# A change to a kernel

A Trainium2 kernel in raw Bass. Each change is traced through the code before it is run; then its result is given, and at the end why.

## The inputs

From the reference program:

~~~python
kernel_name = 'mk_macaron_d2_jaxref_r8_b773a1'
~~~

The reference program's inputs, by name, type and shape:

~~~text
L0_attn_x: float32 [8, 512, 256]
L0_attn_Wq: float32 [256, 256]
L0_attn_bq: float32 [256]
L0_attn_Wk: float32 [256, 256]
L0_attn_bk: float32 [256]
L0_attn_Wv: float32 [256, 256]
L0_attn_bv: float32 [256]
L0_attn_Wo: float32 [256, 256]
L0_attn_bo: float32 [256]
L0_ffn_gate_w: float32 [16, 256]
L0_ffn_sgate_w: float32 [1, 256]
L0_ffn_w13: float32 [16, 352, 256]
L0_ffn_w2: float32 [16, 256, 176]
L0_ffn_shared_gate_up_w: float32 [1408, 256]
L0_ffn_shared_down_w: float32 [256, 704]
L1_attn_S_n: float32 [2, 256]
L1_attn_W_Q: float32 [256, 256]
L1_attn_hh_b: float32 [256]
L1_attn_gn_weight: float32 [256]
L1_attn_gn_bias: float32 [256]
L1_ffn_W: float32 [256, 256]
L1_ffn_b: float32 [256]
L1_ffn_lora_A: float32 [8, 16, 256]
L1_ffn_lora_B: float32 [8, 256, 16]
L1_ffn_gate_w: float32 [8, 256]
L1_ffn_gate_b: float32 [8]
~~~

## The kernel

This version passes the check below. Parts that the changes do not touch are left out, as marked.

~~~python
from contextlib import ExitStack
import concourse.bass as bass
import numpy as np
from concourse import mybir
# ... lines 5 to 10 stand in the diff
P = 128
B, T, E = 8, 512, 256
TILES = T // P
KT = E // P
NE, TOPK = 16, 4
# ... lines 16 to 21 stand in the diff
ROWS = STACK + 3
LE, LK, R = 8, 2, 16
LR = LE * R
LCOLS = E + LR + LE
RD = 64
G, GC = 32, 8
# ... lines 28 to 30 left out
class Chain:
    def __init__(self, eng, sem, per, need):
        self.eng, self.sem, self.per, self.need = eng, sem, per, need
    def start(self, it):
        self.it, self.n = it, 0
    def step(self, ins, stand=None):
        self.n += 1
        ins.then_inc(self.sem, 1)
# ... lines 39 to 45 stand in the diff
        def sem(name):
            return ctx.enter_context(nc.semaphore(name))
        X = sb("X", [P, B * TILES, E])
        w13 = sb("w13", [P, KT, UNITS * 2 * I])
        w2 = sb("w2", [P, 2, UNITS * E])
# ... lines 51 to 61 left out
        bmix = sb("bmix", [P, E])
        gnw = sb("gnw", [P, E])
        gnb = sb("gnb", [P, E])
        ident = sb("ident", [P, P])
# ... lines 66 to 72 stand in the diff
        mhalf = sb("mhalf", [P, G * TILES])
        stats = sb("stats", [P, TILES, 6])
        mv = sb("mv", [P, B * TILES, 2])
        mvb = sb("mvb", [P, TILES, 2])
        veps = sb("veps", [P, TILES])
# ... lines 78 to 89 stand in the diff
            if dt != F32:
                ap = ap.bitcast(dt)
            if len(shape) == 3:
                ap = ap.rearrange("p (a b) -> p a b", b=shape[2])
            if len(shape) == 4:
# ... lines 95 to 105 stand in the diff
        counted = []
        def sems(ph, names):
            made = {n: sem(f"{ph}_{n}") for n in names.split()}
# ... lines 109 to 118 stand in the diff
            eng.wait_ge(sem, n + 1)
        def stand(eng, sem, n):
            need(eng, sem, n)
            eng.sem_inc(s_stood, 1)
        def each_batch(eng):
            return eng.Fori(0, B)
        def ln_vector(v, s, b, with_stats=True):
            if with_stats:
                for j in range(TILES):
                    v.bn_stats(stats[:, j, :], X[:, b * TILES + j, :]).then_inc(s["stats"], 1)
                stand(v, s["stats"], (b + 1) * TILES)
                for j in range(TILES):
                    v.bn_aggr(mvb[:, j, :], stats[:, j, :]).then_inc(s["aggr"], 1)
                need(v, s["aggr"], (b + 1) * TILES)
                v.tensor_copy(mv[:, bass.ds(b * TILES, TILES), :], mvb[:, :, :]).then_inc(s["mv"], 1)
                need(v, s["rstd"], b + 1)
            need(v, s["xt"], b)
            for j in range(TILES):
                t = b * TILES + j
                v.tensor_scalar(xn[:, j, :], X[:, t, :], mv[:, t, 0:1], rstd[:, bass.ds(t, 1)],
                                ALU.subtract, ALU.mult).then_inc(s["xn"], 1)
        def ln_gpsimd(g, s, b):
# ... lines 141 to 143 left out
            g.tensor_tensor(rstd[:, bass.ds(b * TILES, TILES)], veps[:, :], mhalf[:, 0:TILES], ALU.pow).then_inc(s["rstd"], 1)
        def ln_tensor(t, s, b):
            need(t, s["xn"], (b + 1) * TILES)
            need(t, s["xnT"], b * KT)
            for k in range(KT):
                for j in range(TILES):
                    m = t.transpose(bank[k][:, j * P:(j + 1) * P], xn[:, j, k * P:(k + 1) * P], ident[:, :])
            m.then_inc(s["xt"], 1)
        def ln_scalar(a, s, b, natural=False):
            need(a, s["xt"], b + 1)
            need(a, s["prev"], b)
            for k in range(KT):
                if natural:
                    dst = xnT[:, k, :].rearrange("p (h t o) -> p h o t", h=2, o=2)
                    src = bank[k][:, :].rearrange("p (h o t) -> p h o t", h=2, o=2)
                else:
                    dst, src = xnT[:, k, :], bank[k][:, :]
                a.activation(dst, src, ACT.Copy).then_inc(s["xnT"], 1)
        used[0] = 0
        lg = part([P, TILES, NE + 1])
        lgs = part([P, TILES, NE])
        top8 = part([P, TILES, 8])
# ... lines 166 to 177 stand in the diff
                ln_tensor(t, s, b)
                need(t, s["xnT"], (b + 1) * KT)
                need(t, s["lg"], b)
                for j in range(TILES):
                    for k in range(KT):
# ... lines 183 to 199 stand in the diff
                need(v, s["prev"], b + 1)
                v.tensor_copy(lg[:, :, :], psL).then_inc(s["lg"], 1)
                stand(v, s["lg"], b + 1)
                for j in range(TILES):
                    ins = v.max(top8[:, j, :], lg[:, j, 0:NE])
                ch.step(ins, stand)
                for j in range(TILES):
# ... lines 207 to 307 stand in the diff
        qk = part([P, 2 * H, D])
        rc = part([P, 2 * H, D])
        rs = part([P, 2 * H, D])
        V = part([P, TILES, H, D + 1])
# ... lines 312 to 532 left out
        used[0] = 0
# ... lines 534 to 543 left out
        gT = part([LR, T])
        def lora_tensor(t, s):
            with each_batch(t) as b:
                ln_tensor(t, s, b)
                need(t, s["xnT"], (b + 1) * KT)
                need(t, s["x"], b * TILES)
                for j in range(TILES):
                    for k in range(KT):
                        m = t.matmul(bank[2 + j][:, 0:LCOLS], xnT[:, k, j * P:(j + 1) * P], wl[:, k, :],
                                     start=(k == 0), stop=(k == KT - 1))
                    m.then_inc(s["up"], 1)
                need(t, s["gated"], b + 1)
                for j in range(TILES):
                    m = t.transpose(bank[6][:, j * P:(j + 1) * P], gxa[:, j, :], ident[:, :])
                m.then_inc(s["tr"], 1)
                need(t, s["gT"], b + 1)
                for j in range(TILES):
                    m = t.matmul(bank[2 + j][:, 0:E], gT[:, j * P:(j + 1) * P], wlb[:, :], start=False, stop=True,
                                 skip_group_check=True)
                    m.then_inc(s["lora"], 1)
        def lora_scalar(a, s):
            with each_batch(a) as b:
                need(a, s["xt"], b + 1)
                need(a, s["up"], b * TILES)
                for k in range(KT):
                    a.activation(xnT[:, k, :], bank[k][:, :], ACT.Copy).then_inc(s["xnT"], 1)
                need(a, s["lg"], b + 1)
                a.activation(lex[:, :, :], ldiff[:, :, :], ACT.Exp).then_inc(s["ex"], 1)
                need(a, s["tr"], b + 1)
                a.activation(gT[:, :], bank[6][:, :], ACT.Copy).then_inc(s["gT"], 1)
        def lora_gpsimd(g, s):
            with each_batch(g) as b:
                ln_gpsimd(g, s, b)
        def lora_vector(v, s):
            ch = Chain(v, s["chain"], 11, need)
            with each_batch(v) as b:
# ... lines 580 to 582 left out
                for j in range(TILES):
                    ins = v.tensor_tensor(llg[:, j, :], bank[2 + j][:, E + LR:LCOLS], bgate[:, :], ALU.add)
                ch.step(ins, stand)
                for j in range(TILES):
                    ins = v.max(ltop[:, j, :], llg[:, j, :])
                ch.step(ins)
                v.tensor_tensor(ldiff[:, :, :], ltop[:, :, 1:2], ltop[:, :, 0:1], ALU.subtract).then_inc(s["lg"], 1)
                for j in range(TILES):
                    ins = v.max_index(lidx[:, j, :], ltop[:, j, :], llg[:, j, :])
                ch.step(ins)
# ... lines 593 to 599 stand in the diff
                ch.step(v.tensor_tensor(lgw[:, :, 1:2], lex[:, :, :], lgw[:, :, 0:1], ALU.mult))
                ch.step(v.tensor_tensor(loh[:, :, :, :], loh[:, :, :, :],
                                        lgw[:, :, :].unsqueeze(3).to_broadcast([P, TILES, LK, LE]), ALU.mult))
                ch.step(v.tensor_reduce(lgm[:, :, :], loh[:, :, :, :].rearrange("p j k e -> p j e k"), AX_X, ALU.add))
                for j in range(TILES):
                    ins = v.tensor_tensor(gxa[:, j, :].rearrange("p (e r) -> p e r", r=R),
                                          bank[2 + j][:, E:E + LR].rearrange("p (e r) -> p e r", r=R),
                                          lgm[:, j, :].unsqueeze(2).to_broadcast([P, LE, R]), ALU.mult)
                ins.then_inc(s["gated"], 1)
                for j in range(TILES):
                    ins = v.tensor_tensor(X[:, b * TILES + j, :], X[:, b * TILES + j, :], blh[:, :], ALU.add)
                ch.step(ins)
                for j in range(TILES):
                    t = b * TILES + j
                    need(v, s["lora"], t + 1)
                    v.scalar_tensor_tensor(out=X[:, t, :], in0=bank[2 + j][:, 0:E], scalar=0.5, in1=X[:, t, :],
                                           op0=ALU.mult, op1=ALU.add).then_inc(s["x"], 1)
                ch.end()
        used[0] = 0
# ... lines 619 to 656 left out
        def mix_vector(v):
            s = mi
            ch = Chain(v, s["chain"], 14, need)
            with each_batch(v) as b:
# ... lines 661 to 682 left out
                wide = [P, TILES * G, GC]
# ... lines 684 to 694 left out
                for c in range(KT):
                    for hf in range(2):
                        x = X[:, b * TILES + 2 * c + hf, :]
                        src = bank[6 + c][:, hf * E:(hf + 1) * E].rearrange("p (o t) -> p t o", o=2)
                        ins = v.tensor_tensor(x.rearrange("p (t o) -> p t o", o=2), x.rearrange("p (t o) -> p t o", o=2), src,
                                              ALU.add)
                    ins.then_inc(s["x"], 1)
                need(v, s["x"], (b + 1) * KT)
                ch.end()
# ... lines 704 to 727 stand in the diff
                sp.dma_start(o[b], X[:, bass.ds(b * TILES, TILES), :].rearrange("p (h o) e -> p h (o e)", o=2)).then_inc(s_out, 16)
# ... lines 729 to 734 stand in the diff
                g.dma_start(dst, d[name]).then_inc(s_w["const"], 16)
            g.dma_start(rope_a[:, :, :, :], d["rope_a"].rearrange("p (n s c) -> p n s c", n=TILES, s=2)).then_inc(s_w["const"], 16)
            g.dma_start(rope_m[:, :, :, :], d["rope_m"].rearrange("p (n s c) -> p n s c", n=TILES, s=2)).then_inc(s_w["const"], 16)
            for dst, name in BIASES:
                n = d[name].shape[0]
                g.dma_start(dst, d[name].rearrange("(a n) -> a n", a=1).to_broadcast([P, n])).then_inc(s_w["const"], 16)
            for dst, name in WEIGHTS:
                g.dma_start(dst[:, :, :], d[name].rearrange("(k p) n -> p k n", p=P)).then_inc(s_w["const"], 16)
# ... lines 743 to 803 stand in the diff
            v.wait_ge(s_w["x"], 16 * B)
            def close(ph, sem_x, n):
                need(v, sem_x, n)
# ... lines 807 to 816 stand in the diff
                elif ph == "mx":
# ... lines 818 to 832 stand in the diff
        cos = np.repeat(np.cos(ang), 2, -1)
        sin = np.stack([-np.sin(ang), np.sin(ang)], -1).reshape(cos.shape)
        return np.stack([cos, sin], -2).astype(np.float32)
    p, n = np.arange(P)[:, None], np.arange(TILES)[None, :]
# ... lines 837 to 839 left out
def kernel(**inputs):
# ... lines 841 to 862 left out
    nc = _bacc.Bacc("TRN2", target_bir_lowering=False, num_devices=1)
    arrays, d = {}, {}
    for name, v in host.items():
# ... lines 866 to 871 stand in the diff
~~~

## The check

Each version is built for the chip and then run in the instruction-level simulator with its race detector on. The run must end, and the outputs must be finite and agree with the reference within bounds. A version can fail by a data race, a semaphore race, a deadlock, NaN or inf, wrong values, a read of memory that it has not written, or a refusal by the build. The simulator fills memory that was never written with NaN and refuses most reads of bytes that still belong to an earlier tile.

## Change 1, to the kernel above

~~~diff
--- before.py
+++ after.py
@@ -5,6 +5,7 @@
 F32 = mybir.dt.float32
 BF16 = mybir.dt.bfloat16
 U32 = mybir.dt.uint32
+I32 = mybir.dt.int32
 ALU = mybir.AluOpType
 ACT = mybir.ActivationFunctionType
 AX_X = mybir.AxisListType.X
@@ -16,6 +17,7 @@
 I = 176
 SH = 704 // I
 UNITS = NE + SH
+SLOT_TILES = B * T * TOPK // P + NE
 HK = I // 2
 H, D = 16, 16
 STACK = 6 * D
@@ -39,7 +41,7 @@
         (stand or self.need)(self.eng, self.sem, self.it * self.per + self.n)
     def end(self):
         assert self.n == self.per, self.n
-def build(nc, d, out):
+def build(nc, d, XS, YS, out):
     with ExitStack() as ctx:
         def sb(name, shape, dt=F32):
             return ctx.enter_context(nc.sbuf_tensor(name, shape, dt))[(slice(None),) * len(shape)]
@@ -66,7 +68,10 @@
         identb = sb("identb", [P, P], BF16)
         mask_qk = sb("mask_qk", [P, P], BF16)
         mask_kq = sb("mask_kq", [P, P], BF16)
-        iota16 = sb("iota16", [P, NE])
+        iota = sb("iota", [P, SLOT_TILES])
+        tri = sb("tri", [P, P], BF16)
+        ones = sb("ones", [P, P], BF16)
+        zeros = sb("zeros", [P, E])
         rope_a = sb("rope_a", [P, TILES, 2, D])
         rope_m = sb("rope_m", [P, TILES, 2, RD])
         epsc = sb("epsc", [P, G * TILES])
@@ -78,12 +83,11 @@
         rstd = sb("rstd", [P, B * TILES])
         xn = sb("xn", [P, TILES, E])
         xnT = sb("xnT", [P, KT, T])
-        ffn_coef = sb("ffn_coef", [P, B * TILES, UNITS])
         work = sb("work", [P, WORK])
         used = [0]
         def part(shape, dt=F32):
             n = int(np.prod(shape[1:]))
-            words = n if dt in (F32, U32) else (n + 1) // 2
+            words = n if dt in (F32, U32, I32) else (n + 1) // 2
             ap = work[0:shape[0], used[0]:used[0] + words]
             used[0] += words
             assert used[0] <= WORK, used[0]
@@ -95,11 +99,13 @@
                 ap = ap.rearrange("p (a b c) -> p a b c", b=shape[2], c=shape[3])
             return ap
         bank = [ctx.enter_context(nc.psum_tensor(f"bank{i}", [P, 512], F32))[:, :] for i in range(8)]
-        s_w = {n: sem(f"s_{n}") for n in ("x", "const", "ffn")}
+        s_w = {n: sem(f"s_{n}") for n in ("x", "const", "ffn", "slots")}
         s_init = sem("s_init")
         s_out = sem("s_out")
         s_pool = sem("s_pool")
         s_go = sem("s_go")
+        s_zero = sem("s_zero")
+        s_again = sem("s_again")
         s_stood = sem("s_stood")
         PHASES = ("f0", "at", "f1", "l0", "mx", "l1")
         done = {p: sem(f"done_{p}") for p in PHASES}
@@ -109,10 +115,12 @@
             counted.extend(made.values())
             return made
         PREP = "stats aggr mv veps rstd xn xt xnT prev"
-        ro = {p: sems(p + "r", PREP + " logits lg chain ex") for p in ("f0", "f1")}
-        un = {p: sems(p + "u", "xn xt xnT up act hid tr hT down acc") for p in ("f0", "f1")}
+        mo = sems("mo", PREP + " logits lg chain ex member count ichain ready sxn sfree scat gidx gat0 gat1 comb cchain "
+                  "u_xn u_xt u_xnT u_up u_act u_hid u_tr u_hT u_down u_acc "
+                  "ld0 ld1 ld2 ld3 r_tx r_xT r_up r_act r_hid r_tr r_hT r_down r_ys st0 st1 st2 st3")
+        software = (mo["scat"], mo["gat0"], mo["gat1"])
         at = sems("at", PREP + " qk v qkb vb rot_c chain split tr qkT s mx m3 m3T m3s maxrow st pexp pv osb on onT oT wo tmp x")
-        lo = {p: sems(p, PREP + " up lg chain ex gated tr gT lora x") for p in ("l0", "l1")}
+        lo = sems("lo", PREP + " up lg chain ex gated tr gT lora x")
         mi = sems("mx", PREP + " up chain th ve rs tr x")
         block = ctx.enter_context(nc.Block())
         def need(eng, sem, n):
@@ -166,12 +174,38 @@
         idx8 = part([P, TILES, 8], U32)
         idxf = part([P, TILES, 8])
         ex = part([P, TILES, NE + 1])
+        exk = part([P, TILES, TOPK])
         den = part([P, TILES])
         rden = part([P, TILES])
         onehot = part([P, TILES, TOPK, NE])
+        chosen = part([P, B * TILES * TOPK, NE], BF16)
+        chosen4 = chosen.rearrange("p (t k) e -> p t k e", k=TOPK)
+        member = part([P, B * TILES, NE], BF16)
+        wk = part([P, B * TILES, TOPK])
+        wsh = part([P, B * TILES])
+        slot = part([P, B * TILES * TOPK], U32)
+        slots16 = part([P, 2, TILES * TOPK], U32)
+        tile_e = part([P, SLOT_TILES], I32)
+        ntile = part([P, 2, NE])
+        ntile_i = part([P, NE], I32)
         sg = part([P, 2, I])
         hid = part([P, 2, I])
         hT = part([HK, 2, 2 * P])
+        xT = part([P, 2, 2 * P])
+        region_a = used[0]
+        big = part([P, SLOT_TILES * NE])
+        region_a_end = used[0]
+        used[0] = region_a
+        xs = part([P, 4, E])
+        ys = part([P, 4, E])
+        used[0] = region_a_end
+        region_b = used[0]
+        tot = part([P, 2, B * TILES, NE])
+        pos = part([P, B * TILES, NE])
+        used[0] = region_b
+        xsc = part([P, 2, TILES, E])
+        used[0] = region_b
+        got = part([P, 2, TOPK, E])
         psL = bank[2][:, 0:TILES * 32].rearrange("p (j c) -> p j c", c=32)[:, :, 0:NE + 1]
         def router_tensor(t, s):
             with each_batch(t) as b:
@@ -183,17 +217,22 @@
                         m = t.matmul(bank[2][:, j * 32:j * 32 + NE + 1], xnT[:, k, j * P:(j + 1) * P],
                                      gates_w[:, k, :], start=(k == 0), stop=(k == KT - 1))
                 m.then_inc(s["prev"], 1)
+            need(t, s["member"], 1)
+            members = member.rearrange("p t e -> p (t e)")
+            t.matmul(bank[3][:, :], tri[:, :], members, start=True, stop=True)
+            t.matmul(bank[4][:, :], ones[:, :], members, start=True, stop=True).then_inc(s["count"], 1)
         def router_scalar(a, s):
             with each_batch(a) as b:
                 ln_scalar(a, s, b)
                 need(a, s["logits"], b + 1)
-                a.activation(ex[:, :, 0:NE], lgs[:, :, :], ACT.Exp).then_inc(s["ex"], 1)
+                a.activation(ex[:, :, 0:NE], lgs[:, :, :], ACT.Exp)
+                a.activation(exk[:, :, :], idxf[:, :, 0:TOPK], ACT.Exp)
                 a.activation(ex[:, :, NE:NE + 1], lg[:, :, NE:NE + 1], ACT.Exp, scale=-1.0).then_inc(s["ex"], 1)
         def router_gpsimd(g, s):
             with each_batch(g) as b:
                 ln_gpsimd(g, s, b)
         def router_vector(v, s):
-            ch = Chain(v, s["chain"], 12, need)
+            ch = Chain(v, s["chain"], 10, need)
             with each_batch(v) as b:
                 ch.start(b)
                 ln_vector(v, s, b)
@@ -207,101 +246,317 @@
                     ins = v.max_index(idx8[:, j, :], top8[:, j, :], lg[:, j, 0:NE])
                 ch.step(ins)
                 ch.step(v.tensor_copy(idxf[:, :, :], idx8[:, :, :]))
+                ch.step(v.tensor_tensor(
+                    chosen4[:, bass.ds(b * TILES, TILES), :, :],
+                    idxf[:, :, 0:TOPK].unsqueeze(3).to_broadcast([P, TILES, TOPK, NE]),
+                    iota[:, 0:NE].unsqueeze(1).unsqueeze(1).to_broadcast([P, TILES, TOPK, NE]), ALU.is_equal))
+                v.tensor_reduce(member[:, bass.ds(b * TILES, TILES), :],
+                                chosen4[:, bass.ds(b * TILES, TILES), :, :].rearrange("p j k e -> p j e k"), AX_X, ALU.max)
                 v.tensor_tensor(lgs[:, :, :], lg[:, :, 0:NE], top8[:, :, 0:1].to_broadcast([P, TILES, NE]),
+                                ALU.subtract)
+                v.tensor_tensor(idxf[:, :, 0:TOPK], top8[:, :, 0:TOPK], top8[:, :, 0:1].to_broadcast([P, TILES, TOPK]),
                                 ALU.subtract).then_inc(s["logits"], 1)
-                ch.step(v.tensor_tensor(
-                    onehot[:, :, :, :], idxf[:, :, 0:TOPK].unsqueeze(3).to_broadcast([P, TILES, TOPK, NE]),
-                    iota16[:, :].unsqueeze(1).unsqueeze(1).to_broadcast([P, TILES, TOPK, NE]), ALU.is_equal))
-                need(v, s["ex"], 2 * b + 2)
+                need(v, s["ex"], b + 1)
                 ch.step(v.tensor_reduce(den[:, :], ex[:, :, 0:NE], AX_X, ALU.add))
                 ch.step(v.reciprocal(rden[:, :], den[:, :]))
                 ch.step(v.tensor_scalar(rden[:, :], rden[:, :], 0.5, None, ALU.mult))
-                ch.step(v.tensor_tensor(lgs[:, :, :], ex[:, :, 0:NE],
-                                        rden[:, :].unsqueeze(2).to_broadcast([P, TILES, NE]), ALU.mult))
-                ch.step(v.tensor_tensor(onehot[:, :, :, :], onehot[:, :, :, :],
-                                        lgs[:, :, :].unsqueeze(2).to_broadcast([P, TILES, TOPK, NE]), ALU.mult))
-                v.tensor_reduce(ffn_coef[:, bass.ds(b * TILES, TILES), 0:NE],
-                                onehot[:, :, :, :].rearrange("p j k e -> p j e k"), AX_X, ALU.add)
+                v.tensor_tensor(wk[:, bass.ds(b * TILES, TILES), :], exk[:, :, :],
+                                rden[:, :].unsqueeze(2).to_broadcast([P, TILES, TOPK]), ALU.mult)
                 ch.step(v.tensor_scalar(den[:, :], ex[:, :, NE], 2.0, 2.0, ALU.mult, ALU.add))
                 ch.step(v.reciprocal(rden[:, :], den[:, :]))
-                ch.step(v.tensor_copy(ffn_coef[:, bass.ds(b * TILES, TILES), NE:UNITS],
-                                      rden[:, :].unsqueeze(2).to_broadcast([P, TILES, SH])))
+                ch.step(v.tensor_copy(wsh[:, bass.ds(b * TILES, TILES)], rden[:, :]))
                 ch.end()
+            v.tensor_copy(den[:, :], rden[:, :]).then_inc(s["member"], 1)
+            c = Chain(v, s["ichain"], 24, need)
+            c.start(0)
+            need(v, s["count"], 1)
+            c.step(v.tensor_copy(tot[:, 0].rearrange("p t e -> p (t e)"), bank[4][:, :]))
+            src, n = 0, 1
+            while n < B * TILES:
+                v.tensor_copy(tot[:, 1 - src, 0:n, :], tot[:, src, 0:n, :])
+                c.step(v.tensor_tensor(tot[:, 1 - src, n:, :], tot[:, src, n:, :], tot[:, src, 0:B * TILES - n, :], ALU.add))
+                src, n = 1 - src, 2 * n
+            flat = tot[:, 1 - src].rearrange("p t e -> p (t e)")
+            c.step(v.tensor_tensor(flat, tot[:, src].rearrange("p t e -> p (t e)"), bank[4][:, :], ALU.subtract))
+            c.step(v.tensor_tensor(pos.rearrange("p t e -> p (t e)"), flat, bank[3][:, :], ALU.add))
+            c.step(v.tensor_scalar(ntile_i[:, :], tot[:, src, B * TILES - 1, :], 1.0 / P,
+                                   (P - 1.0) / P - 0.5 + 0.5 / P, ALU.mult, ALU.add))
+            c.step(v.tensor_copy(ntile[:, 0, :], ntile_i[:, :]))
+            e_src, n = 0, 1
+            while n < NE:
+                v.tensor_copy(ntile[:, 1 - e_src, 0:n], ntile[:, e_src, 0:n])
+                c.step(v.tensor_tensor(ntile[:, 1 - e_src, n:], ntile[:, e_src, n:], ntile[:, e_src, 0:NE - n], ALU.add))
+                e_src, n = 1 - e_src, 2 * n
+            ends = ntile[:, e_src, :]
+            starts = ntile[:, 1 - e_src, :]
+            c.step(v.tensor_copy(starts, ntile_i[:, :]))
+            c.step(v.tensor_tensor(starts, ends, starts, ALU.subtract))
+            c.step(v.tensor_scalar(starts, starts, float(P), None, ALU.mult))
+            c.step(v.tensor_tensor(pos[:, :, :], pos[:, :, :], starts.unsqueeze(1).to_broadcast([P, B * TILES, NE]), ALU.add))
+            picked = big[:, 0:B * TILES * TOPK * NE].rearrange("p (t k e) -> p t k e", k=TOPK, e=NE)
+            c.step(v.tensor_tensor(picked, chosen4[:, :, :, :], pos[:, :, :].unsqueeze(2).to_broadcast([P, B * TILES, TOPK, NE]),
+                                   ALU.mult))
+            slotf = tot[:, 0].rearrange("p t e -> p (t e)")[:, 0:B * TILES * TOPK]
+            c.step(v.tensor_reduce(slotf, big[:, 0:B * TILES * TOPK * NE].rearrange("p (a e) -> p a e", e=NE), AX_X, ALU.add))
+            c.step(v.tensor_copy(slot[:, :], slotf))
+            table = big[0:1, :].rearrange("p (i e) -> p i e", e=NE)
+            wide = [1, SLOT_TILES, NE]
+            c.step(v.tensor_tensor(table, iota[0:1, :].unsqueeze(2).to_broadcast(wide), ends[0:1].unsqueeze(1).to_broadcast(wide),
+                                   ALU.is_ge))
+            tef = pos.rearrange("p t e -> p (t e)")[0:1, 0:SLOT_TILES]
+            c.step(v.tensor_reduce(tef, table, AX_X, ALU.add))
+            c.step(v.tensor_scalar(tile_e[0:1, :], tef, float(NE - 1), None, ALU.min))
+            c.end()
+            v.tensor_copy(den[:, :], rden[:, :]).then_inc(s["ready"], 1)
         AHEAD = 2
-        def unit_up(t, s, u, j, e):
-            need(t, s["hid"], u + 1)
+        NU = SH * TILES
+        HALF = B // 2
+        def shared_tensor(t, s, b):
+            need(t, s["u_xn"], (b + 1) * TILES)
+            need(t, s["u_xnT"], b * KT)
             for k in range(KT):
-                m = t.matmul(bank[2 + j % 2][:, 0:2 * I], xnT[:, k, j * P:(j + 1) * P],
-                             w13[:, k, bass.ds(e * (2 * I), 2 * I)], start=(k == 0), stop=(k == KT - 1))
-            m.then_inc(s["up"], 1)
-        def unit_tr(t, s, u, j):
-            need(t, s["hid"], u + 1 + AHEAD)
-            need(t, s["hT"], u + 1)
-            for c in range(2):
-                m = t.transpose(bank[4 + j % 2][0:HK, c * P:(c + 1) * P], hid[:, j % 2, c * HK:(c + 1) * HK],
-                                ident[:, :])
-            m.then_inc(s["tr"], 1)
-        def unit_down(t, s, u, j, e):
-            need(t, s["hT"], u + 1 + AHEAD)
-            need(t, s["acc"], u + 1)
-            for c in range(2):
-                m = t.matmul(bank[6 + j % 2][:, 0:E], hT[:, j % 2, c * P:(c + 1) * P],
-                             w2[0:HK, c, bass.ds(e * E, E)], start=(c == 0), stop=(c == 1))
-            m.then_inc(s["down"], 1)
-        def units_tensor(t, s):
-            with each_batch(t) as b:
-                ln_tensor(t, s, b)
-                stand(t, s["xnT"], (b + 1) * KT)
-                with t.Fori(0, UNITS) as e:
-                    u = (b * UNITS + e) * TILES
-                    for j in range(TILES + 2):
-                        if j < TILES:
-                            unit_up(t, s, u + j, j, e)
-                        if 1 <= j <= TILES:
-                            unit_tr(t, s, u + j - 1, j - 1)
-                        if j >= 2:
-                            unit_down(t, s, u + j - 2, j - 2, e)
-        def units_scalar(a, s):
-            a.sem_inc(s["hT"], AHEAD)
-            with each_batch(a) as b:
-                need(a, s["xt"], b + 1)
-                need(a, s["up"], b * UNITS * TILES)
+                for j in range(TILES):
+                    m = t.transpose(bank[k][:, j * P:(j + 1) * P], xn[:, j, k * P:(k + 1) * P], ident[:, :])
+            m.then_inc(s["u_xt"], 1)
+            need(t, s["u_xnT"], (b + 1) * KT)
+            for q in range(NU + 2):
+                if q < NU:
+                    e, j = NE + q // TILES, q % TILES
+                    need(t, s["u_hid"], b * NU + q + 1)
+                    for k in range(KT):
+                        m = t.matmul(bank[2 + q % 2][:, 0:2 * I], xnT[:, k, j * P:(j + 1) * P],
+                                     w13[:, k, e * 2 * I:(e + 1) * 2 * I], start=(k == 0), stop=(k == KT - 1))
+                    m.then_inc(s["u_up"], 1)
+                if 1 <= q <= NU:
+                    i = q - 1
+                    need(t, s["u_hid"], b * NU + i + 1 + AHEAD)
+                    need(t, s["u_hT"], b * NU + i + 1)
+                    for c in range(2):
+                        m = t.transpose(bank[4 + i % 2][0:HK, c * P:(c + 1) * P], hid[:, i % 2, c * HK:(c + 1) * HK], ident[:, :])
+                    m.then_inc(s["u_tr"], 1)
+                if q >= 2:
+                    i = q - 2
+                    e = NE + i // TILES
+                    need(t, s["u_hT"], b * NU + i + 1 + AHEAD)
+                    need(t, s["u_acc"], b * NU + i + 1)
+                    for c in range(2):
+                        m = t.matmul(bank[6 + i % 2][:, 0:E], hT[:, i % 2, c * P:(c + 1) * P], w2[0:HK, c, e * E:(e + 1) * E],
+                                     start=(c == 0), stop=(c == 1))
+                    m.then_inc(s["u_down"], 1)
+        def shared_scalar(a, s, b):
+            need(a, s["u_xt"], b + 1)
+            need(a, s["u_up"], b * NU)
+            for k in range(KT):
+                a.activation(xnT[:, k, :], bank[k][:, :], ACT.Copy).then_inc(s["u_xnT"], 1)
+            for q in range(NU + 1):
+                if q < NU:
+                    need(a, s["u_up"], b * NU + q + 1)
+                    need(a, s["u_hid"], b * NU + q + 1)
+                    a.activation(sg[:, q % 2, :], bank[2 + q % 2][:, 0:I], ACT.Silu).then_inc(s["u_act"], 1)
+                if q >= 1:
+                    i = q - 1
+                    need(a, s["u_tr"], b * NU + i + 1 + AHEAD)
+                    need(a, s["u_down"], b * NU + i + 1)
+                    a.activation(hT[:, i % 2, :], bank[4 + i % 2][0:HK, 0:2 * P], ACT.Copy).then_inc(s["u_hT"], 1)
+        def shared_vector(v, s, b, between):
+            need(v, s["u_xt"], b)
+            for j in range(TILES):
+                t = b * TILES + j
+                v.tensor_scalar(xn[:, j, :], X[:, t, :], mv[:, t, 0:1], rstd[:, bass.ds(t, 1)],
+                                ALU.subtract, ALU.mult).then_inc(s["u_xn"], 1)
+            for q in range(NU + 2):
+                if q < NU:
+                    need(v, s["u_act"], b * NU + q + 1)
+                    need(v, s["u_tr"], b * NU + q + 1)
+                    v.scalar_tensor_tensor(out=hid[:, q % 2, :], in0=sg[:, q % 2, :], scalar=wsh[:, bass.ds(b * TILES + q % TILES, 1)],
+                                           in1=bank[2 + q % 2][:, I:2 * I], op0=ALU.mult, op1=ALU.mult).then_inc(s["u_hid"], 1)
+                if q >= 2:
+                    i = q - 2
+                    t = b * TILES + i % TILES
+                    need(v, s["u_down"], b * NU + i + 1 + AHEAD)
+                    v.tensor_tensor(X[:, t, :], X[:, t, :], bank[6 + i % 2][:, 0:E], ALU.add).then_inc(s["u_acc"], 1)
+                    between(i)
+        def scatter_vector(v, s, b, h):
+            need(v, s["sfree"], b + 1)
+            v.tensor_copy(slots16[:, h, :], slot[:, bass.ds(b * TILES * TOPK, TILES * TOPK)])
+            for j in range(TILES):
+                t = b * TILES + j
+                ins = v.tensor_scalar(xsc[:, h, j, :], X[:, t, :], mv[:, t, 0:1], rstd[:, bass.ds(t, 1)], ALU.subtract, ALU.mult)
+            ins.then_inc(s["sxn"], 1)
+        def scatter_gpsimd(g, s, b, h):
+            need(g, s["sxn"], b + 1)
+            g.sem_inc(s_stood, 1)
+            for j in range(TILES):
+                for k in range(TOPK):
+                    c = j * TOPK + k
+                    g.indirect_dma_start(XS[:, :], bass.IndirectOffsetOnAxis(slots16[:, h, c:c + 1], 0),
+                                         xsc[:, h, j, :], None).then_inc(s["scat"], 16)
+            g.wait_ge(s["scat"], (b + 1) * TILES * TOPK * 16)
+            g.sem_inc(s["sfree"], 1)
+        def gather_gpsimd(g, s, tile, q):
+            need(g, s["comb"], tile + 1)
+            g.sem_inc(s_stood, 1)
+            for k in range(TOPK):
+                c = (q % (2 * TILES)) * TOPK + k
+                idx = slots16.rearrange("p a c -> p (a c)")[:, c:c + 1]
+                g.indirect_dma_start(got[:, q % 2, k, :], None, YS[:, :], bass.IndirectOffsetOnAxis(idx, 0)).then_inc(s[f"gat{q % 2}"], 16)
+        def combine_vector(v, s, ch, i, q):
+            tile = i * 2 * TILES + q
+            need(v, s["u_acc"], (i + HALF) * NU + 2 * q + 2 + AHEAD)
+            v.wait_ge(s[f"gat{q % 2}"], (i * TILES + q // 2 + 1) * TOPK * 16)
+            for k in range(TOPK):
+                ins = v.scalar_tensor_tensor(out=X[:, tile, :], in0=got[:, q % 2, k, :], scalar=wk[:, tile, k:k + 1],
+                                             in1=X[:, tile, :], op0=ALU.mult, op1=ALU.add)
+                if k < TOPK - 1:
+                    ch.step(ins)
+            ins.then_inc(s["comb"], 1)
+            need(v, s["comb"], tile + 1 + AHEAD)
+        UNROLL = 4
+        def routed(eng, step):
+            for r in range(UNROLL):
+                step(0, r, lambda lag, r=r: 0 <= r - lag)
+            with eng.Fori(1, SLOT_TILES // UNROLL - 1) as n:
+                for r in range(UNROLL):
+                    step(n, r, lambda lag: True)
+            for r in range(UNROLL + 2):
+                n = SLOT_TILES // UNROLL - 1
+                step(n, r, lambda lag, r=r: r - lag < UNROLL)
+        def expert_of(t, i):
+            return t.value_load(tile_e[0:1, bass.ds(i, 1)], min_val=0, max_val=NE - 1)
+        def routed_tensor(t, s):
+            def turn(n, r):
+                i = n * UNROLL + r
+                need(t, s[f"ld{r % UNROLL}"], 16 * (n + r // UNROLL + 1))
+                need(t, s["r_xT"], i + 1)
                 for k in range(KT):
-                    a.activation(xnT[:, k, :], bank[k][:, :], ACT.Copy).then_inc(s["xnT"], 1)
-                with a.Fori(0, UNITS) as e:
-                    u = (b * UNITS + e) * TILES
-                    for j in range(TILES + 1):
-                        if j < TILES:
-                            need(a, s["up"], u + j + 1)
-                            need(a, s["hid"], u + j + 1)
-                            a.activation(sg[:, j % 2, :], bank[2 + j % 2][:, 0:I], ACT.Silu).then_inc(s["act"], 1)
-                        if j >= 1:
-                            i = j - 1
-                            need(a, s["tr"], u + i + 1 + AHEAD)
-                            need(a, s["down"], u + i + 1)
-                            a.activation(hT[:, i % 2, :], bank[4 + i % 2][0:HK, 0:2 * P], ACT.Copy).then_inc(s["hT"], 1)
-        def units_vector(v, s):
-            v.sem_inc(s["hid"], AHEAD)
-            v.sem_inc(s["acc"], AHEAD)
-            v.sem_inc(s["tr"], AHEAD)
-            v.sem_inc(s["down"], AHEAD)
-            with each_batch(v) as b:
-                ln_vector(v, s, b, with_stats=False)
-                with v.Fori(0, UNITS) as e:
-                    u = (b * UNITS + e) * TILES
-                    for j in range(TILES + 2):
-                        if j < TILES:
-                            need(v, s["act"], u + j + 1)
-                            need(v, s["tr"], u + j + 1)
-                            v.scalar_tensor_tensor(out=hid[:, j % 2, :], in0=sg[:, j % 2, :],
-                                                   scalar=ffn_coef[:, b * TILES + j, bass.ds(e, 1)],
-                                                   in1=bank[2 + j % 2][:, I:2 * I],
-                                                   op0=ALU.mult, op1=ALU.mult).then_inc(s["hid"], 1)
-                        if j >= 2:
-                            i = j - 2
-                            t = b * TILES + i
-                            need(v, s["down"], u + i + 1 + AHEAD)
-                            v.tensor_tensor(X[:, t, :], X[:, t, :], bank[6 + i % 2][:, 0:E], ALU.add).then_inc(s["acc"], 1)
+                    m = t.transpose(bank[r % 2][:, k * P:(k + 1) * P], xs[:, r % UNROLL, k * P:(k + 1) * P], ident[:, :])
+                m.then_inc(s["r_tx"], 1)
+            def step(n, r, has):
+                i = n * UNROLL + r
+                if has(-1):
+                    turn(n, r + 1)
+                if has(0):
+                    e = expert_of(t, i)
+                    need(t, s["r_xT"], i + 1 + AHEAD)
+                    need(t, s["r_hid"], i + 1)
+                    for k in range(KT):
+                        m = t.matmul(bank[2 + r % 2][:, 0:2 * I], xT[:, r % 2, k * P:(k + 1) * P],
+                                     w13[:, k, bass.ds(e * (2 * I), 2 * I)], start=(k == 0), stop=(k == KT - 1))
+                    m.then_inc(s["r_up"], 1)
+                if has(1):
+                    h = (r - 1) % 2
+                    need(t, s["r_hid"], i + AHEAD)
+                    need(t, s["r_hT"], i)
+                    for c in range(2):
+                        m = t.transpose(bank[4 + h][0:HK, c * P:(c + 1) * P], hid[:, h, c * HK:(c + 1) * HK], ident[:, :])
+                    m.then_inc(s["r_tr"], 1)
+                if has(2):
+                    h = r % 2
+                    e = expert_of(t, i - 2)
+                    need(t, s["r_hT"], i - 1 + AHEAD)
+                    need(t, s["r_ys"], i - 1)
+                    for c in range(2):
+                        m = t.matmul(bank[6 + h][:, 0:E], hT[:, h, c * P:(c + 1) * P], w2[0:HK, c, bass.ds(e * E, E)],
+                                     start=(c == 0), stop=(c == 1))
+                    m.then_inc(s["r_down"], 1)
+            need(t, s["u_acc"], HALF * NU + AHEAD)
+            turn(0, 0)
+            routed(t, step)
+        def routed_scalar(a, s):
+            def copy_x(n, r):
+                i = n * UNROLL + r
+                need(a, s["r_tx"], i + 1 + UNROLL)
+                need(a, s["r_up"], i + 1)
+                a.activation(xT[:, r % 2, :], bank[r % 2][:, 0:2 * P], ACT.Copy).then_inc(s["r_xT"], 1)
+            def step(n, r, has):
+                i = n * UNROLL + r
+                if has(-1):
+                    copy_x(n, r + 1)
+                if has(0):
+                    need(a, s["r_up"], i + 1 + AHEAD)
+                    need(a, s["r_hid"], i + 1)
+                    a.activation(sg[:, r % 2, :], bank[2 + r % 2][:, 0:I], ACT.Silu).then_inc(s["r_act"], 1)
+                if has(1):
+                    h = (r - 1) % 2
+                    need(a, s["r_tr"], i + AHEAD)
+                    need(a, s["r_down"], i)
+                    a.activation(hT[:, h, :], bank[4 + h][0:HK, 0:2 * P], ACT.Copy).then_inc(s["r_hT"], 1)
+            copy_x(0, 0)
+            routed(a, step)
+        def routed_vector(v, s):
+            def step(n, r, has):
+                i = n * UNROLL + r
+                if has(0):
+                    need(v, s["r_act"], i + 1)
+                    need(v, s["r_tr"], i + 1)
+                    v.tensor_tensor(hid[:, r % 2, :], sg[:, r % 2, :], bank[2 + r % 2][:, I:2 * I], ALU.mult).then_inc(s["r_hid"], 1)
+                if has(2):
+                    need(v, s["r_down"], i - 1 + AHEAD)
+                    need(v, s[f"st{(r - 2) % UNROLL}"], 16 * (n + (r - 2) // UNROLL))
+                    v.tensor_copy(ys[:, (r - 2) % UNROLL, :], bank[6 + r % 2][:, 0:E]).then_inc(s["r_ys"], 1)
+            routed(v, step)
+        def routed_sync(sp, s):
+            def load(n, r):
+                i = n * UNROLL + r
+                need(sp, s["r_tx"], i + 1)
+                sp.dma_start(xs[:, r % UNROLL, :], XS[bass.ds(i * P, P), :]).then_inc(s[f"ld{r % UNROLL}"], 16)
+            def step(n, r, has):
+                i = n * UNROLL + r
+                if has(-2):
+                    load(n, r + 2)
+                if has(2):
+                    need(sp, s["r_ys"], i - 1 + AHEAD)
+                    sp.dma_start(YS[bass.ds((i - 2) * P, P), :], ys[:, (r - 2) % UNROLL, :]).then_inc(s[f"st{(r - 2) % UNROLL}"], 16)
+            sp.wait_ge(s["scat"], 16 * B * TILES * TOPK)
+            load(0, 0)
+            load(0, 1)
+            routed(sp, step)
+        def moe_tensor(t, s):
+            router_tensor(t, s)
+            need(t, s["ready"], 1)
+            with t.Fori(0, HALF) as i:
+                shared_tensor(t, s, i)
+            routed_tensor(t, s)
+            need(t, s["r_ys"], SLOT_TILES + AHEAD)
+            with t.Fori(0, HALF) as i:
+                shared_tensor(t, s, i + HALF)
+        def moe_scalar(a, s):
+            router_scalar(a, s)
+            with a.Fori(0, HALF) as i:
+                shared_scalar(a, s, i)
+            routed_scalar(a, s)
+            with a.Fori(0, HALF) as i:
+                shared_scalar(a, s, i + HALF)
+        def moe_vector(v, s):
+            for n in ("u_hid", "u_acc", "u_tr", "u_down", "u_hT", "r_hid", "r_ys", "r_tr", "r_down", "r_hT", "r_xT", "r_up",
+                      "comb", "sfree"):
+                v.sem_inc(s[n], AHEAD)
+            v.sem_inc(s["r_tx"], UNROLL)
+            router_vector(v, s)
+            with v.Fori(0, HALF) as i:
+                scatter_vector(v, s, 2 * i, 0)
+                shared_vector(v, s, i, lambda q: scatter_vector(v, s, 2 * i + 1, 1) if q == NU // 2 else None)
+            routed_vector(v, s)
+            ch = Chain(v, s["cchain"], 2 * TILES * (TOPK - 1), need)
+            with v.Fori(0, HALF) as i:
+                ch.start(i)
+                v.tensor_copy(slots16.rearrange("p a c -> p (a c)"),
+                              slot[:, bass.ds(i * 2 * TILES * TOPK, 2 * TILES * TOPK)]).then_inc(s["gidx"], 1)
+                shared_vector(v, s, i + HALF,
+                              lambda q: combine_vector(v, s, ch, i, q // 2) if q % 2 else None)
+                ch.end()
+        def moe_gpsimd(g, s):
+            router_gpsimd(g, s)
+            g.wait_ge(s_w["slots"], 16)
+            with g.Fori(0, HALF) as i:
+                for h in range(2):
+                    scatter_gpsimd(g, s, 2 * i + h, h)
+            for r in range(UNROLL):
+                need(g, s[f"st{r}"], 16 * SLOT_TILES // UNROLL)
+            with g.Fori(0, HALF) as i:
+                need(g, s["gidx"], i + 1)
+                for q in range(2 * TILES):
+                    gather_gpsimd(g, s, i * 2 * TILES + q, q)
         used[0] = 0
         QT, KTt = (w2[:, i, 0:H * T // 2].bitcast(BF16).rearrange("p (h t) -> p h t", t=T) for i in range(2))
         stk = part([P, 2 * H, STACK], BF16)
@@ -593,7 +848,7 @@
                 ch.step(v.tensor_copy(lidxf[:, :, :], lidx[:, :, :]))
                 ch.step(v.tensor_tensor(
                     loh[:, :, :, :], lidxf[:, :, 0:LK].unsqueeze(3).to_broadcast([P, TILES, LK, LE]),
-                    iota16[:, 0:LE].unsqueeze(1).unsqueeze(1).to_broadcast([P, TILES, LK, LE]), ALU.is_equal))
+                    iota[:, 0:LE].unsqueeze(1).unsqueeze(1).to_broadcast([P, TILES, LK, LE]), ALU.is_equal))
                 need(v, s["ex"], b + 1)
                 ch.step(v.tensor_scalar(ldiff[:, :, :], lex[:, :, :], 1.0, None, ALU.add))
                 ch.step(v.reciprocal(lgw[:, :, 0:1], ldiff[:, :, :]))
@@ -704,24 +959,39 @@
         INIT = 2
         mask_f = (hh[:, 0, 0:P], hh[:, 1, 0:P])
         BIASES = ((bqkv[:, :], "bqkv"), (bo[:, :], "bo"), (bl[:, :], "bl"), (bgate[:, :], "bgate"), (bmix[:, :], "bmix"),
-                  (gnw[:, :], "gnw"), (gnb[:, :], "gnb"), (iota16[:, :], "iota16"))
+                  (gnw[:, :], "gnw"), (gnb[:, :], "gnb"), (iota[:, :], "iota"))
         WEIGHTS = ((wqkv, "wqkv"), (wo, "wo"), (wl, "wl"), (wmix, "wmix"))
         CONSTS = 16 * (3 + 2 + len(BIASES) + len(WEIGHTS) + 1)
+        def restart(sp, s):
+            for c in s.values():
+                sp.sem_clear(c)
+                if c not in software:
+                    sp.sem_inc(c, 1)
+            sp.sem_inc(s_again, 1)
         @block.sync
         def _(sp):
             x = d["L0_attn_x"].rearrange("b (h p o) e -> b p h (o e)", h=2, o=2)
             for b in range(B):
                 sp.dma_start(X[:, bass.ds(b * TILES, TILES), :].rearrange("p (h o) e -> p h (o e)", o=2), x[b]).then_inc(s_w["x"], 16)
             for c in counted:
-                sp.sem_inc(c, 1)
+                if c not in software:
+                    sp.sem_inc(c, 1)
             sp.sem_inc(s_go, 1)
+            sp.wait_ge(s_zero, 1)
+            sp.dma_start(XS.rearrange("(i p) e -> p i e", p=P), zeros[:, :].unsqueeze(1).to_broadcast([P, SLOT_TILES, E]))\
+              .then_inc(s_w["slots"], 16)
             for dst, name in ((gates_w, "gates_w"), (w13, "w13")):
                 sp.dma_start(dst[:, :, :], d[name].rearrange("(k p) n -> p k n", p=P)).then_inc(s_w["ffn"], 16)
             sp.dma_start(w2[0:HK, :, :], d["w2"].rearrange("(k p) n -> p k n", p=HK)).then_inc(s_w["ffn"], 16)
+            routed_sync(sp, mo)
             sp.wait_ge(done["f0"], 1)
+            restart(sp, mo)
             attn_sync(sp)
             sp.wait_ge(done["at"], 1)
             sp.dma_start(w2[0:HK, :, :], d["w2"].rearrange("(k p) n -> p k n", p=HK)).then_inc(s_w["ffn"], 16)
+            routed_sync(sp, mo)
+            sp.wait_ge(done["l0"], 1)
+            restart(sp, lo)
             sp.wait_ge(done["l1"], 1)
             o = out.rearrange("b (h p o) e -> b p h (o e)", h=2, o=2)
             for b in range(B):
@@ -729,6 +999,7 @@
             sp.wait_ge(s_out, 16 * B)
         @block.gpsimd
         def _(g):
+            g.memset(zeros[:, :], 0.0).then_inc(s_zero, 1)
             g.memset(epsc[:, :], EPS).then_inc(s_pool, 1)
             g.memset(mhalf[:, :], -0.5).then_inc(s_pool, 1)
             for dst, name in ((ident, "ident"), (mask_f[0], "mask_qk"), (mask_f[1], "mask_kq")):
@@ -743,61 +1014,63 @@
             g.dma_start(wlb[:, :], d["wlb"]).then_inc(s_w["const"], 16)
             g.wait_ge(s_pool, 2)
             g.wait_ge(s_go, 1)
-            router_gpsimd(g, ro["f0"])
+            moe_gpsimd(g, mo)
             g.wait_ge(done["f0"], 1)
             attn_gpsimd(g)
             g.wait_ge(done["at"], 1)
-            router_gpsimd(g, ro["f1"])
+            g.wait_ge(s_again, 1)
+            moe_gpsimd(g, mo)
             g.wait_ge(done["f1"], 1)
-            lora_gpsimd(g, lo["l0"])
+            lora_gpsimd(g, lo)
             g.wait_ge(done["l0"], 1)
             mix_gpsimd(g)
             g.wait_ge(done["mx"], 1)
-            lora_gpsimd(g, lo["l1"])
+            g.wait_ge(s_again, 2)
+            lora_gpsimd(g, lo)
         @block.scalar
         def _(a):
             a.wait_ge(s_go, 1)
-            router_scalar(a, ro["f0"])
-            units_scalar(a, un["f0"])
+            moe_scalar(a, mo)
             a.wait_ge(done["f0"], 1)
             attn_scalar(a)
             a.wait_ge(done["at"], 1)
-            router_scalar(a, ro["f1"])
-            units_scalar(a, un["f1"])
+            a.wait_ge(s_again, 1)
+            moe_scalar(a, mo)
             a.wait_ge(done["f1"], 1)
-            lora_scalar(a, lo["l0"])
+            lora_scalar(a, lo)
             a.wait_ge(done["l0"], 1)
             mix_scalar(a)
             a.wait_ge(done["mx"], 1)
-            lora_scalar(a, lo["l1"])
+            a.wait_ge(s_again, 2)
+            lora_scalar(a, lo)
         @block.tensor
         def _(t):
             t.wait_ge(s_w["const"], CONSTS)
             t.wait_ge(s_w["ffn"], 48)
             t.wait_ge(s_init, INIT)
             t.wait_ge(s_go, 1)
-            router_tensor(t, ro["f0"])
-            need(t, ro["f0"]["lg"], B)
-            units_tensor(t, un["f0"])
+            moe_tensor(t, mo)
             t.wait_ge(done["f0"], 1)
             attn_tensor(t)
             t.wait_ge(done["at"], 1)
-            router_tensor(t, ro["f1"])
-            need(t, ro["f1"]["lg"], B)
+            t.wait_ge(s_again, 1)
             t.wait_ge(s_w["ffn"], 64)
-            units_tensor(t, un["f1"])
+            moe_tensor(t, mo)
             t.wait_ge(done["f1"], 1)
-            lora_tensor(t, lo["l0"])
+            lora_tensor(t, lo)
             t.wait_ge(done["l0"], 1)
             mix_tensor(t)
             t.wait_ge(done["mx"], 1)
-            lora_tensor(t, lo["l1"])
+            t.wait_ge(s_again, 2)
+            lora_tensor(t, lo)
         @block.vector
         def _(v):
             v.wait_ge(s_w["const"], CONSTS)
             v.wait_ge(s_go, 1)
             v.tensor_copy(identb[:, :], ident[:, :])
             v.tensor_copy(mask_qk[:, :], mask_f[0])
+            v.memset(ones[:, :], 1.0)
+            v.tensor_scalar(tri[:, :], mask_f[0], 0.0, None, ALU.is_lt)
             v.tensor_copy(mask_kq[:, :], mask_f[1]).then_inc(s_init, 1)
             v.tensor_scalar(blh[:, :], bl[:, :], 0.5, None, ALU.mult).then_inc(s_init, 1)
             v.wait_ge(s_init, INIT)
@@ -807,10 +1080,12 @@
                 v.tensor_copy(stats[:, 0, 0:1], mv[:, 0, 0:1]).then_inc(done[ph], 1)
                 v.wait_ge(done[ph], 1)
             for ph in ("f0", "at", "f1", "l0", "mx", "l1"):
+                if ph in ("f1", "l1"):
+                    v.wait_ge(s_again, 1 if ph == "f1" else 2)
                 if ph in ("f0", "f1"):
-                    router_vector(v, ro[ph])
-                    units_vector(v, un[ph])
-                    close(ph, un[ph]["acc"], B * UNITS * TILES + AHEAD)
+                    moe_vector(v, mo)
+                    need(v, mo["comb"], B * TILES + AHEAD)
+                    close(ph, mo["u_acc"], B * NU + AHEAD)
                 elif ph == "at":
                     attn_vector(v)
                     close(ph, at["x"], B * TILES)
@@ -818,15 +1093,15 @@
                     mix_vector(v)
                     close(ph, mi["x"], B * KT)
                 else:
-                    lora_vector(v, lo[ph])
-                    close(ph, lo[ph]["x"], B * TILES)
+                    lora_vector(v, lo)
+                    close(ph, lo["x"], B * TILES)
 def tables():
     c = {}
     c["ident"] = np.eye(P, dtype=np.float32)
     q, k = np.arange(P)[:, None], np.arange(P)[None, :]
     c["mask_qk"] = np.where(k > q, np.float32(NEG), np.float32(0))
     c["mask_kq"] = np.ascontiguousarray(c["mask_qk"].T)
-    c["iota16"] = np.arange(NE, dtype=np.float32)
+    c["iota"] = np.arange(SLOT_TILES, dtype=np.float32)
     def rope(pos, dim):
         inv = (np.float32(1) / np.power(np.float32(10000.0), np.arange(0, dim, 2, dtype=np.float32) / np.float32(dim))).astype(np.float32)
         ang = pos.astype(np.float32)[..., None] * inv
@@ -866,6 +1141,7 @@
         arrays[f"in_{name}"] = _np.ascontiguousarray(v)
         d[name] = nc.dram_tensor(f"in_{name}", v.shape, _mybir.dt.from_np(v.dtype), kind="ExternalInput").ap()
     out = nc.dram_tensor("out_x", (B, T, E), F32, kind="ExternalOutput").ap()
-    build(nc, d, out)
+    XS, YS = (nc.dram_tensor(n, (SLOT_TILES * P, E), F32, kind="Internal").ap() for n in ("slots_in", "slots_out"))
+    build(nc, d, XS, YS, out)
     r = _run(nc, [arrays], core_ids=[0])
     return r.results[0]["out_x"]
~~~

### Trace

1. Hunks in order.
 - Constants: I32, SLOT_TILES = 8*512*4/128 + 16 = 144; `build` takes DRAM XS and YS.
 - SBUF: `iota` [P,144], `tri`, `ones`, `zeros` replace `iota16`; `ffn_coef` goes.
 - Semaphores: one set `mo` for f0 and f1, one `lo` for l0 and l1; `s_zero`, `s_again`, `slots`.
 - Work parts: `chosen`, `member`, `wk`, `wsh`, `slot`, `slots16`, `tile_e`, `xT`; `big` aliases `xs`/`ys`; `tot`/`pos` alias `xsc` and `got`.
 - Router: chain of 10, then an index chain of 24.
 - New shared, scatter, routed, gather and combine parts on banks 0-7.
 - Sync: zeroing of XS, `routed_sync`, `restart`. Blocks, `tables` and DRAM tensors follow.

2. Space. Outside `work`, 640 words go and 128+64+64+256 = 512 come. Inside, the parts sum to about 8448 words, guarded by `assert used[0] <= WORK`; the line that sets WORK is left out, so that total stays undecided. `xs`+`ys` is 2048 words inside `big`'s 2304. The semaphore sets shrink from doubled to single.

3. Router chain. Steps: max, max_index, idxf, chosen4, den, rden, 0.5 scale, den, reciprocal, wsh: 10, as declared. `idxf` is overwritten with logit differences; is chosen4 still reading it? The chosen4 `ch.step` waits first. `ex` now rises once per batch, on the last of three activations, and the wait is `b + 1`. `wk` reads `rden` before it is rewritten; the following den step is waited before that rewrite.

4. Index chain. Steps: 1 copy, 5 prefix steps, flat, pos, ntile_i, ntile (10), 4 prefix steps (14), starts three times (17), pos, picked, slotf, slot (21), table, tef, tile_e: 24. After five swaps src = 1, so `flat` = tot[:,0] holds the exclusive tile sum. `tri` is 1 where k > q, so as the stationary operand it gives an exclusive count over partitions. Both matmuls are 32*16 = 512 columns, one bank each; `count` rises on the second, and matmuls complete in program order, as the Trainium skill states for TensorE.

5. Is the tile count right? The offset is 127.5/128 - 0.5 = 0.496: count 0 gives 0.496, 1 gives 0.504, 128 gives 1.496, 129 gives 1.504. Rounded to nearest this is the ceiling. The Trainium skill does not say how the integer write rounds; the -0.5 is meant for nearest. The sum is at most 143 tiles under 144, and `ALU.min` caps the expert at 15 for unused tiles.

6. The weights: old coefficient 0.5*exp(l-max)/den on the hidden; new `exk*rden` on the output of a linear down projection. Equal. Shared 1/(2+2exp(-l)) is unchanged.

7. Scatter. `sfree` starts 1+2 = 3; b=0 asks 2, b=1 asks 3, b=2 asks 4, met after batch 0's 16 scatters are fully waited. Buffer h = b%2 follows. Does shared work alter X before its scatter reads it? Trip i scatters batches 2i and 2i+1; shared changes batch i. At i=0 batch 0 is read first; at i=3 shared changes batch 3, scattered in trip 1. Rows are unique by construction, so concurrent scatters touch different rows. A checker that takes the whole XS as each target would object; no printed line settles that.

8. XS padding: rows that no token fills are read by the loads. `zeros` is memset, `s_zero` waited, the DMA counted on `slots`, and gpsimd waits 16 before scattering. In f1 padding holds old finite rows, whose results no slot refers to.

9. Routed pipeline. Initial values: r_tx 5; r_xT, r_up, r_hid, r_tr, r_hT, r_down, r_ys 3; r_act, ld, st 1.
 - load i asks r_tx ≥ i+2: tiles 0-3 pass, tile 4 needs transpose 0.
 - turn i asks ld ≥ 16*(count)+1, and r_xT ≥ i+2, so bank i%2 was copied out for i-2.
 - up i asks r_xT ≥ i+4 = 3+i+1, and r_hid ≥ i+2, tile i-2 consumed.
 - tr i-1 asks r_hid ≥ i+3 and r_hT ≥ i+1: hidden i-1 ready, copy i-3 done.
 - down i-2 asks r_hT ≥ i+2 and r_ys ≥ i: copy i-2 done, evacuation i-4 done.
 - scalar hT copy i-1 asks r_tr ≥ i+3 and r_down ≥ i+1.
 - vector ys at r=0 asks st2 ≥ 16*(n-1)+1: tile 4(n-1)+2 has n-1 earlier stores.
 - Last block n=35: loads end at r=1, turns at r=2, ups at 3, downs at r=5 (tile 143).
 All counts agree.

10. Can the routed part hang? Vector at step i waits act i, from up i, from xT i, which scalar copies in step i-1. Tensor's tr i-1 needs hid i-1 and copy i-3. Sync's store i-2 needs ys i-2, after its load i+2 is issued. No cycle.

11. Stage borders. Tensor waits `u_acc` HALF*16+AHEAD before banks 0-7 change use, and `r_ys` 144+AHEAD before returning. Scalar's `sg`, `hT` and `xnT` writes follow tensor counts. `xs` lands on `big` only after all scatters, which follow the vector's index chain. `got` lands on `xsc` after gpsimd has waited for every scatter and every store (16*36 on each st).

12. Gather and combine. comb starts 3; tile 2 asks 4, so `got` slot 0 is free. gat parity wait (4i+q//2+1)*64 covers one group in flight. The combine after shared unit 2q+1 waits `u_acc` to that unit. At i=3 combine touches batch 7 while shared adds to it: xn was read at the start of `shared_vector`, and both writers are on vector with `u_acc` and `comb` waits between. Chain 8*3 = 24 matches.

13. `restart`: does any wait or increment on `mo` remain when sync clears? done["f0"] follows the last comb and u_acc. Gpsimd's last gathers, scalar's last hT (through tensor's down) and the st counts all lie before those; sync's own waits are in order. Every other engine waits `s_again` before f1, and vector before its AHEAD increments. Vector's increments on scalar's and tensor's counters precede the `logits` and `ready` that those engines wait for. `lo` behaves likewise with `s_again` 2.

14. Operands: gpsimd touches only SBUF and DRAM; vector takes at most one PSUM input in each new op. The low-precision write is a max of 0/1 values, not a sum. `value_load` reads `tile_e` after `ready`.

15. Weighing: no certain fault stands. The riskiest new access is the slot-indexed traffic through XS and YS, closed by `sp.wait_ge(s["scat"], 16 * B * TILES * TOPK)` and the four `st` waits. Residual doubt is the WORK bound, integer rounding and the checker's view of indirect writes. The forecast is a pass.

Verdict before the run: it passes the check (chance of passing: 69 in 100).

### Result

The version deadlocked.

~~~text
DeadlockException: Deadlock detected!
simulate(): machine quiescent with 5 timeline(s) still parked — deadlock:
  The program has branches, so an instruction said to be still to come may never run.
  Core 0: PL is stuck at I-1023 (DMACopy, kernel.py:392): it waits for descriptor-ring space: Sem138 is 0 and must be >= 1024.
  Core 0: ACT is stuck at I-2369 (EventSemaphore, just before kernel.py:470): mo_r_tx (Sem156) is 5 and must be >= 6. PE I-5437 (Matmult, kernel.py:432) would add 1, but comes 2 instructions after I-5435, where PE is stuck; 11 more instructions would add to it.
  Core 0: DVE is stuck at I-9266 (EventSemaphore, just before kernel.py:492): mo_r_act (Sem159) is 1 and must be >= 2. ACT I-2376 (Activation, kernel.py:478) would add 1, but comes 5 instructions after I-2369, where ACT is stuck; 11 more instructions would add to it.
  Core 0: PE is stuck at I-5435 (EventSemaphore, just before kernel.py:432): mo_ld0 (Sem152) is 1 and must be >= 17. SP I-427 (DMACopy, kernel.py:502) would add 16, but comes 1 instruction after I-426, where SP is stuck; 2 more instructions would add to it.
  Core 0: SP is stuck at I-426 (EventSemaphore, just before kernel.py:502): mo_scat (Sem136) is 1552 and must be >= 2048. PL I-1020 (DMACopy, kernel.py:392) adds 16 on each pass of its loop, and PL is stuck in that loop at I-1023; 31 more instructions would add to it.
~~~

## Trying a fix

PL waits at a scatter (kernel.py:392) for ring space until Sem138 reaches 1024. Counting names from mo_scat (Sem136) and mo_ld0 (Sem152) makes Sem138 mo_gat0, used only by gathers. It ends f0 at 4 trips * 4 even q * TOPK * 16 = 1024. This is f1: the 32 scatter instructions of one pass leave exactly the reported 31. mo_scat is 1552, or 97 scatters. `restart` ran `sp.sem_clear(c)` on gat0 although the Pool descriptor ring still frees f0's gathers by that count. The lost 1024 never returns; SP, PE, ACT and DVE follow. Step 13 weighed only the kernel's own waits. A repair can preserve every software-DMA count until the ring has used it. Separate f1 semaphores do so and leave the wait arithmetic unchanged; scat and gat1 need the same.

~~~diff
--- before.py
+++ after.py
@@ -119,5 +119,6 @@
                   "u_xn u_xt u_xnT u_up u_act u_hid u_tr u_hT u_down u_acc "
                   "ld0 ld1 ld2 ld3 r_tx r_xT r_up r_act r_hid r_tr r_hT r_down r_ys st0 st1 st2 st3")
-        software = (mo["scat"], mo["gat0"], mo["gat1"])
+        mo2 = {**mo, **sems("mo2", "scat gat0 gat1")}
+        software = tuple(m[n] for m in (mo, mo2) for n in ("scat", "gat0", "gat1"))
         at = sems("at", PREP + " qk v qkb vb rot_c chain split tr qkT s mx m3 m3T m3s maxrow st pexp pv osb on onT oT wo tmp x")
         lo = sems("lo", PREP + " up lg chain ex gated tr gT lora x")
@@ -965,6 +966,6 @@
         def restart(sp, s):
             for c in s.values():
-                sp.sem_clear(c)
                 if c not in software:
+                    sp.sem_clear(c)
                     sp.sem_inc(c, 1)
             sp.sem_inc(s_again, 1)
@@ -990,5 +991,5 @@
             sp.wait_ge(done["at"], 1)
             sp.dma_start(w2[0:HK, :, :], d["w2"].rearrange("(k p) n -> p k n", p=HK)).then_inc(s_w["ffn"], 16)
-            routed_sync(sp, mo)
+            routed_sync(sp, mo2)
             sp.wait_ge(done["l0"], 1)
             restart(sp, lo)
@@ -1020,5 +1021,5 @@
             g.wait_ge(done["at"], 1)
             g.wait_ge(s_again, 1)
-            moe_gpsimd(g, mo)
+            moe_gpsimd(g, mo2)
             g.wait_ge(done["f1"], 1)
             lora_gpsimd(g, lo)
@@ -1084,5 +1085,5 @@
                     v.wait_ge(s_again, 1 if ph == "f1" else 2)
                 if ph in ("f0", "f1"):
-                    moe_vector(v, mo)
+                    moe_vector(v, mo if ph == "f0" else mo2)
                     need(v, mo["comb"], B * TILES + AHEAD)
                     close(ph, mo["u_acc"], B * NU + AHEAD)
~~~

The f0 counts stay at 2048, 1024 and 1024, so the ring can free old entries during f1, while the new counters start at zero and match the unchanged waits. Sync, gpsimd and vector all use the new set; scalar and tensor wait on none of the three. Three more semaphores should fit, the last printed set ending near Sem236. The remaining risk is a race or wrong value later in f1 or beyond, which the deadlock hid. Chance of passing: 84 in 100.

The patched version passed the check.

The run confirms that keeping `scat`, `gat0` and `gat1` uncleared ends the deadlock, and no race or wrong value was hidden behind it; the patched version was not run on a chip. The patch cures the fault, adds no wait, and gives up only the reuse of three semaphores. "used only by gathers" is too narrow: `combine_vector` also waits on `gat0`. Apart from `scat`, `gat0` and `gat1`, no semaphore that a printed GpSimd DMA increments was cleared.

## Why change 1 failed

The deciding rule is that the space of a GpSimd-issued DMA in the descriptor ring is given back through that DMA's own completion semaphore, at the count recorded for it. It comes from the message's words `waits for descriptor-ring space`. Before the change each phase had its own semaphores and nothing printed cleared one. The Trainium skill (DMA: Bandwidth & Descriptors) says to dedicate a semaphore to DMA, at 0 at first use; whether a chip would hang here is unclear.

The trace in hindsight. Step 13 went wrong. It asked "does any wait or increment on `mo` remain when sync clears?" and counted only waits written in the kernel. That the data had landed was right: the last combines had waited for every gather. It was assumed that a landed DMA has no further use for its semaphore.

The trace never quoted `software` or asked why the change sets those three semaphores apart, although the loop in `restart` takes them in and skips only their increment. That question, put beside f1's 128 scatters on the same queue, would have led to the ring.

Step 10's "No cycle" covered only the routed pipeline's own waits and left out GpSimd's queue. The counts in steps 7, 9 and 12 hold. The doubt in step 15 about indirect writes was not the fault, and the patched version keeps those writes.

To carry over. When a change clears and reuses semaphores across phases, list separately those that GpSimd-issued DMAs increment, and check whether a later DMA on that queue still needs the old count for descriptor-ring space, even after all data has landed.
